# A change to a kernel

A Trainium2 kernel in Tile for eight cores. Each change is traced through the code before it is run; then its result is given, and at the end why.

## The inputs

From the reference program:

~~~python
kernel_name = 'mk_adaln_d1_jaxref_r8_9987db'
~~~

The reference program's inputs, by name, type and shape, before any split over the cores:

~~~text
L0_attn_x: bfloat16 [2, 1024, 128]
L0_attn_w_down_q: bfloat16 [64, 128]
L0_attn_w_down_kv: bfloat16 [64, 128]
L0_attn_w_up_q: bfloat16 [1024, 64]
L0_attn_w_up_k: bfloat16 [1024, 64]
L0_attn_w_up_v: bfloat16 [1024, 64]
L0_attn_w_out: bfloat16 [128, 1024]
L0_attn_ln_scale: bfloat16 [128]
L0_attn_ln_bias: bfloat16 [128]
L0_ffn_gate_w: bfloat16 [128, 8]
L0_ffn_gate_b: bfloat16 [8]
L0_ffn_w1: bfloat16 [8, 128, 512]
L0_ffn_b1: bfloat16 [8, 512]
L0_ffn_w2: bfloat16 [8, 512, 128]
L0_ffn_b2: bfloat16 [8, 128]
L0_c: bfloat16 [2, 128]
L0_wmod: bfloat16 [128, 768]
~~~

## The kernel

This version passes the check below. Lines that stand in the diff are not repeated here, as marked.

~~~python
import numpy as np
import concourse.bass as bass
from concourse import mybir
F32 = mybir.dt.float32
BF = mybir.dt.bfloat16
H16 = mybir.dt.float16
AF = mybir.ActivationFunctionType
OP = mybir.AluOpType
# ... lines 9 to 18 stand in the diff
        "L0_attn_w_up_v": ("hbm", None),
        "L0_attn_w_out": (None, "hbm"),
    }
def _rope_table():
    inv = 1.0 / 10000.0 ** (np.arange(0, 64, 2, dtype=np.float32) / 64)
    fr = np.outer(np.arange(1024, dtype=np.float32), inv)
    cos = np.concatenate([np.cos(fr), np.cos(fr)], -1)[:, ::2]
    sin = np.concatenate([np.sin(fr), np.sin(fr)], -1)[:, ::2]
    tab = np.zeros((4, 128, 512), np.float16)
    for b in range(4):
        col = np.arange(256)
        tok = 256 * b + 2 * (col % 128) + col // 128
        for p in range(128):
            d = p % 64
            tab[b, p, :256] = cos[tok, d // 2]
            tab[b, p, 256:] = sin[tok, d // 2] * (1.0 if d % 2 else -1.0)
    return tab.reshape(512, 512)
def _consts():
    c = np.zeros((128, 128 + 128 + 32), np.float16)
    c[:, :128] = np.eye(128)
    perm = np.zeros((128, 128))
    for i in range(128):
        perm[i, i ^ 1] = 1
    c[:, 128:256] = perm
    for p in range(128):
        for i in range(4):
            c[p, 256 + i * 8 + 2 * i + p // 64] = 1
    return c
def kernel(tc, ins, outs):
    nc = tc.nc
# ... lines 49 to 63 stand in the diff
        W = es.enter_context(tc.sbuf_pool(name="work", bufs=3))
        PB = es.enter_context(tc.sbuf_pool(name="pbuf", bufs=4))
# ... lines 66 to 93 stand in the diff
        wv = T([128, 4, 64], BF, "wv")
# ... lines 95 to 169 stand in the diff
            pp = pm.tile([128, 512], F32, name="m")
            pb = pp[:].bitcast(BF)
            for i in range(4):
                nc.tensor.transpose(pb[:, i * 128:(i + 1) * 128], wqk[:, i, :], idm[:])
# ... lines 174 to 339 stand in the diff
        for t in range(2):
# ... lines 341 to 431 stand in the diff
            cc.remote_dma_broadcast_einops(allf[:], fin[:], remote_sem=recv, repeat="R p f -> S p R f")
            cc.wait_inc(recv, 16, acquire=[allf[:]])
        nc.sync.dma_start(out=out[:, :, :].rearrange("b s d -> (b s) d").rearrange("(r p t) d -> p r (t d)", r=8, p=128), in_=allf[:])
~~~

## The check

Each version is built for the chip and then run in the instruction-level simulator with its race detector on. The run must end, and the outputs must be finite and agree with the reference within bounds. A version can fail by a data race, a semaphore race, a deadlock, NaN or inf, wrong values, a read of memory that it has not written, or a refusal by the build. The simulator fills memory that was never written with NaN and refuses most reads of bytes that still belong to an earlier tile. Tile gives a tile its slot at its first write; tiles of one tag take their slots in the order in which the code first writes them, while other ready work may be reordered; a deadlock over slots is found when the kernel is built. The race detector takes semaphore waits and drains, with what follows from them, as order. Queue order serves between TensorE's matmuls and transposes, except in the row-tile case below; on another engine it does not order a compute instruction's write after an earlier compute instruction's read, whatever the distance. It also counts as data races, when nothing orders them, two engines on one PSUM bank and 32-partition quadrant, reads included; two matmuls from different row tiles of one tiling mode into one bank and quadrant; and two Pool instructions in which different Q7 cores both read or both write the same 16 partitions, the cores being counted from each operand's start partition. A wait on an engine's compute instruction covers its earlier compute instructions. Most reads of SBUF or PSUM bytes last written under another tensor's name are refused, padding included.

## Change 1, to the kernel above

~~~diff
--- before.py
+++ after.py
@@ -9,10 +9,9 @@
 AX = mybir.AxisListType
 ALPHA = 0.42
 C0 = 30.0
-BIG = 1.0e30
 def input_shard_spec():
     return {
-        "L0_attn_x": ("core_a", None, None),
+        "L0_attn_x": ("core_a", ("core_b", "hbm"), None),
         "L0_c": ("core_a", None),
         "L0_attn_w_up_q": ("hbm", None),
         "L0_attn_w_up_k": ("hbm", None),
@@ -49,15 +48,7 @@
     out = outs[0]
     tab_d = nc.inline_tensor(_rope_table(), name="rope_tab")
     con_d = nc.inline_tensor(_consts(), name="con_tab")
-    mb = np.zeros((8, 8, 512), np.float32)
-    for e in range(8):
-        mb[e, e, :] = -BIG
-    import ml_dtypes
-    mb_d = nc.inline_tensor(mb.reshape(8, 4096).astype(ml_dtypes.bfloat16), name="mask_tab")
-    pid = nc.partition_id()
-    r4 = pid % 4
-    blocks = [3 - (r4 + 2) % 4, r4, (r4 + 2) % 4, 3 - r4]
-    px = nc.s_assert_within(pid + 1 - 2 * (pid % 2), 0, 7)
+    groups = [list(range(8))]
     from contextlib import ExitStack
     with ExitStack() as es:
         P = es.enter_context(tc.sbuf_pool(name="persist", bufs=1))
@@ -66,28 +57,31 @@
         ps = es.enter_context(tc.psum_pool(name="ps", bufs=2))
         po = es.enter_context(tc.psum_pool(name="po", bufs=2))
         pm = es.enter_context(tc.psum_pool(name="pm", bufs=2))
-        nc.scalar.preload_act_table_set("natural_log_exp_and_others")
         def T(shape, dt, name):
             return P.tile(shape, dt, name=name)
-        X = T([128, 4, 2, 128], BF, "X")
-        xf = ins["L0_attn_x"][:, :, :].rearrange("b s d -> (b s) d")
-        for i in range(4):
-            nc.sync.dma_start(out=X[:, i], in_=xf[bass.ds(blocks[i] * 256, 256), :].rearrange("(p t) d -> p t d", p=128))
+        X = T([128, 2, 128], BF, "X")
+        nc.sync.dma_start(out=X[:], in_=ins["L0_attn_x"][:, :, :].rearrange("b (p t) d -> p (b t) d", p=128))
         ccol = T([128, 1], BF, "ccol")
         nc.scalar.dma_start(out=ccol[:], in_=ins["L0_c"][:, :].rearrange("o d -> d o"))
         wmod = T([128, 768], BF, "wmod")
         nc.scalar.dma_start(out=wmod[:], in_=ins["L0_wmod"][:, :])
+        wd = T([128, 128], BF, "wd")
+        nc.sync.dma_start(out=wd[0:64, :], in_=ins["L0_attn_w_down_q"][:, :])
+        nc.sync.dma_start(out=wd[64:128, :], in_=ins["L0_attn_w_down_kv"][:, :])
         con = T([128, 288], H16, "con")
         nc.scalar.dma_start(out=con[:], in_=con_d[:, :])
-        wd = T([128, 128], BF, "wd")
-        nc.scalar.dma_start(out=wd[0:64, :], in_=ins["L0_attn_w_down_q"][:, :])
-        nc.scalar.dma_start(out=wd[64:128, :], in_=ins["L0_attn_w_down_kv"][:, :])
         lnsb = T([128, 2], BF, "lnsb")
-        nc.scalar.dma_start(out=lnsb[:, 0:1], in_=ins["L0_attn_ln_scale"][:].unsqueeze(1))
-        nc.scalar.dma_start(out=lnsb[:, 1:2], in_=ins["L0_attn_ln_bias"][:].unsqueeze(1))
+        nc.sync.dma_start(out=lnsb[:, 0:1], in_=ins["L0_attn_ln_scale"][:].unsqueeze(1))
+        nc.sync.dma_start(out=lnsb[:, 1:2], in_=ins["L0_attn_ln_bias"][:].unsqueeze(1))
         wqk = T([128, 4, 128], BF, "wqk")
         nc.scalar.dma_start(out=wqk[:, :, 0:64], in_=ins["L0_attn_w_up_q"][:, :].rearrange("(n p) c -> p n c", p=128))
         nc.scalar.dma_start(out=wqk[:, :, 64:128], in_=ins["L0_attn_w_up_k"][:, :].rearrange("(n p) c -> p n c", p=128))
+        nc.scalar.preload_act_table_set("natural_log_exp_and_others")
+        pid = nc.partition_id()
+        r4 = pid % 4
+        blocks = [r4, 3 - (r4 + 2) % 4, (r4 + 2) % 4, 3 - r4]
+        slots = [nc.s_assert_within(pid - r4 + b, 0, 7) for b in blocks]
+        px = slots[1]
         CS = T([128, 4, 512], H16, "CS")
         for i in range(4):
             nc.sync.dma_start(out=CS[:, i, :], in_=tab_d[bass.ds(blocks[i] * 128, 128), :])
@@ -95,75 +89,47 @@
         nc.sync.dma_start(out=wv[:], in_=ins["L0_attn_w_up_v"][:, :].rearrange("(n p) c -> p n c", p=128))
         wo = T([128, 512], BF, "wo")
         nc.sync.dma_start(out=wo[:], in_=ins["L0_attn_w_out"][:, :])
-        gw = T([128, 8], BF, "gw")
-        nc.sync.dma_start(out=gw[:], in_=ins["L0_ffn_gate_w"][:, :])
-        gbt = T([128, 8], BF, "gbt")
-        nc.sync.dma_start(out=gbt[:], in_=ins["L0_ffn_gate_b"][:].partition_broadcast(128))
-        w1 = T([128, 8, 512], BF, "w1")
-        nc.gpsimd.dma_start(out=w1[:], in_=ins["L0_ffn_w1"][:, :, :].rearrange("e d h -> d e h"))
-        w2 = T([128, 8, 4, 128], BF, "w2")
-        nc.gpsimd.dma_start(out=w2[:], in_=ins["L0_ffn_w2"][:, :, :].rearrange("e (c p) d -> p e c d", p=128))
-        mbt = T([9, 8, 512], BF, "mbt")
-        nc.gpsimd.dma_start(out=mbt[0:8], in_=mb_d[:, :].rearrange("k (e h) -> k e h", e=8))
-        nc.gpsimd.dma_start(out=mbt[8:9], in_=ins["L0_ffn_b1"][:, :].unsqueeze(0))
-        b2 = T([8, 128], BF, "b2")
-        nc.gpsimd.dma_start(out=b2[:], in_=ins["L0_ffn_b2"][:, :])
+        QK = T([128, 8, 1536], H16, "QK")
+        CK = T([128, 8, 66], H16, "CK")
+        nc.gpsimd.memset(QK[64:128, :, 0:256], -1.0)
+        nc.gpsimd.memset(QK[64:128, :, 256:512], 8.0 * C0 / 63.0)
         idh = con[:, 0:128]
         idb = T([128, 128], BF, "idb")
         nc.vector.tensor_copy(idb[:], con[:, 0:128])
         pmb = T([128, 128], BF, "pmb")
         nc.vector.tensor_copy(pmb[:], con[:, 128:256])
-        id32 = T([128, 128], F32, "id32")
-        nc.vector.tensor_copy(id32[:], con[:, 0:128])
-        sel = T([128, 4, 8], BF, "sel")
-        nc.vector.tensor_copy(sel[:].rearrange("p a b -> p (a b)"), con[:, 256:288])
         eps = T([128, 1], F32, "eps")
         nc.vector.memset(eps[:], 1e-5)
         tiny = T([128, 1], F32, "tiny")
         nc.vector.memset(tiny[:], 1e-18)
-        mc0 = T([128, 1], F32, "mc0")
-        nc.vector.memset(mc0[:], -C0)
         sl = T([128, 4], F32, "sl")
         nc.scalar.activation(sl[:, 0:1], ccol[:], AF.Exp, scale=-1.0)
         nc.vector.tensor_scalar(sl[:, 1:2], sl[:, 0:1], 1.0, None, OP.add)
         nc.vector.reciprocal(sl[:, 2:3], sl[:, 1:2])
-        nc.vector.tensor_tensor(sl[:, 3:4], sl[:, 2:3], ccol[:], OP.mult)
         sbc = T([128, 128], H16, "sbc")
-        nc.vector.tensor_copy(sbc[:], sl[:, 3:4].broadcast_to([128, 128]))
+        nc.vector.tensor_scalar(sbc[:], ccol[:].broadcast_to([128, 128]), sl[:, 2:3], None, OP.mult)
         mps = ps.tile([128, 1024], F32, name="s")
         nc.tensor.matmul(mps[:, 0:512], sbc[:], wmod[:, 0:512], start=True, stop=True)
         nc.tensor.matmul(mps[:, 512:768], sbc[:], wmod[:, 512:768], start=True, stop=True)
         MOD = T([128, 6, 128], F32, "MOD")
-        nc.vector.tensor_copy(MOD[:].rearrange("p a b -> p (a b)"), mps[:, 0:768])
         a1h = T([128, 128], H16, "a1h")
-        nc.vector.tensor_scalar(a1h[:], MOD[:, 1], 1.0, None, OP.add)
+        nc.scalar.activation(a1h[:], mps[:, 128:256], AF.Identity, bias=1.0)
         sah = T([128, 128], H16, "sah")
-        nc.vector.tensor_copy(sah[:], MOD[:, 0])
-        cb1 = T([128, 128], F32, "cb1")
-        nc.vector.tensor_scalar(cb1[:], MOD[:, 4], 1.0, None, OP.add)
-        G = []
-        for j, nm in ((2, "ga"), (5, "gb")):
-            g = T([128, 128], F32, nm)
-            s = W.tile([128, 128], F32, name="gs")
-            nc.vector.tensor_scalar(s[:], MOD[:, j], 0.0, None, OP.is_ge)
-            nc.vector.tensor_scalar(s[:], s[:], 2.0, -1.0, OP.mult, OP.add)
-            nc.vector.tensor_tensor(g[:], MOD[:, j], s[:], OP.mult)
-            nc.vector.scalar_tensor_tensor(g[:], g[:], 0.25, s[:], OP.max, OP.mult)
-            G.append(g)
-        ga, gb = G
+        nc.scalar.copy(sah[:], mps[:, 0:128])
+        nc.scalar.copy(MOD[:, 2:6].rearrange("p a b -> p (a b)"), mps[:, 256:768])
         wdp = pm.tile([128, 512], F32, name="m")
         wdpb = wdp[:].bitcast(BF)
         nc.tensor.transpose(wdpb[:, 0:128], wd[:], idb[:])
         wdT = T([128, 128], H16, "wdT")
-        nc.vector.tensor_copy(wdT[:], wdpb[:, 0:128])
+        nc.scalar.copy(wdT[:], wdpb[:, 0:128])
+        lns32 = T([128, 1], F32, "lns32")
+        nc.scalar.copy(lns32[:], lnsb[:, 0:1])
         wdTs = T([128, 128], H16, "wdTs")
-        lns32 = T([128, 1], F32, "lns32")
-        nc.vector.tensor_copy(lns32[:], lnsb[:, 0:1])
-        nc.vector.tensor_scalar(wdTs[:], wdpb[:, 0:128], lns32[:], None, OP.mult)
+        nc.scalar.activation(wdTs[:], wdpb[:, 0:128], AF.Copy, scale=lns32[:])
         cbp = pm.tile([128, 512], F32, name="m")
         nc.tensor.matmul(cbp[:, 0:1], wdT[:], lnsb[:, 1:2], start=True, stop=True)
         cbias = T([128, 1], F32, "cbias")
-        nc.vector.tensor_copy(cbias[:], cbp[:, 0:1])
+        nc.scalar.copy(cbias[:], cbp[:, 0:1])
         WT = []
         for nm, idm in (("WT", idb), ("WTs", pmb)):
             t = T([128, 512], H16, nm)
@@ -174,166 +140,277 @@
             nc.scalar.copy(t[:], pb[:, 0:512])
             WT.append(t)
         WT, WTs = WT
-        woT = T([128, 4, 128], BF, "woT")
+        def stats(src, nm):
+            st = P.tile([128, 2, 6], F32, name=nm + "s")
+            mv = P.tile([128, 2, 2], F32, name=nm + "v")
+            rs = P.tile([128, 2], F32, name=nm + "r")
+            for t in range(2):
+                nc.vector.bn_stats(st[:, t, :], src[:, t, :])
+            for t in range(2):
+                nc.vector.bn_aggr(mv[:, t, :], st[:, t, :])
+            nc.scalar.activation(rs[:], mv[:, :, 1], AF.Ln, bias=eps[:])
+            nc.scalar.activation(rs[:], rs[:], AF.Exp, scale=-0.5)
+            return mv, rs
+        H = T([128, 2, 128], H16, "H")
+        z = T([128, 2, 128], H16, "z")
+        mv, rs = stats(X, "l1")
+        for t in range(2):
+            nc.vector.tensor_scalar(z[:, t, :], X[:, t, :], mv[:, t, 0:1], rs[:, t:t + 1], OP.subtract, OP.mult)
+        nc.vector.tensor_tensor(z[:], z[:], a1h[:].unsqueeze(1).broadcast_to([128, 2, 128]), OP.mult)
+        nc.vector.tensor_tensor(H[:], z[:], sah[:].unsqueeze(1).broadcast_to([128, 2, 128]), OP.add)
+        mv, rs = stats(H, "l2")
+        n2 = T([128, 2, 128], H16, "n2")
         pp = pm.tile([128, 512], F32, name="m")
-        pb = pp[:].bitcast(BF)
-        for i in range(4):
-            nc.tensor.transpose(pb[:, i * 128:(i + 1) * 128], wo[:, i * 128:(i + 1) * 128], idb[:])
-        nc.scalar.copy(woT[:].rearrange("p a b -> p (a b)"), pb[:, 0:512])
-        WVO = T([128, 4, 128], H16, "WVO")
-        for hh in range(2):
-            rr = slice(hh * 64, hh * 64 + 64)
-            pp = pm.tile([128, 512], F32, name="m")
-            for i in range(4):
-                nc.tensor.matmul(pp[rr, i * 128:(i + 1) * 128], wv[rr, i, :], woT[rr, i, :], start=True, stop=True)
-            nc.vector.tensor_copy(WVO[rr].rearrange("p a b -> p (a b)"), pp[rr, :])
-        def ln_coef(st, n, nm):
-            m = P.tile([128, n], F32, name=nm + "m")
-            d = P.tile([128, n], F32, name=nm + "d")
-            v = P.tile([128, n], F32, name=nm + "v")
-            rs = P.tile([128, n], F32, name=nm + "r")
-            nmr = P.tile([128, n], F32, name=nm + "n")
-            nc.vector.tensor_tensor(m[:], st[:, :, 1], st[:, :, 4], OP.add)
-            nc.vector.tensor_tensor(d[:], st[:, :, 1], st[:, :, 4], OP.subtract)
-            nc.vector.tensor_tensor(v[:], st[:, :, 2], st[:, :, 5], OP.add)
-            nc.vector.tensor_tensor(d[:], d[:], d[:], OP.mult)
-            nc.vector.scalar_tensor_tensor(v[:], d[:], 32.0, v[:], OP.mult, OP.add)
-            nc.scalar.activation(v[:], v[:], AF.Ln, scale=1.0 / 128, bias=eps[:])
-            nc.scalar.activation(rs[:], v[:], AF.Exp, scale=-0.5)
-            nc.vector.scalar_tensor_tensor(nmr[:], m[:], -0.5, rs[:], OP.mult, OP.mult)
-            return rs, nmr
-        H = T([128, 8, 128], H16, "H")
-        hT = T([128, 1024], H16, "hT")
-        cT = T([128, 1024], H16, "cT")
-        CK = T([128, 8, 66], H16, "CK")
+        pb = pp[:].bitcast(H16)
+        for t in range(2):
+            nc.vector.tensor_scalar(n2[:, t, :], H[:, t, :], mv[:, t, 0:1], rs[:, t:t + 1], OP.subtract, OP.mult)
+            nc.tensor.transpose(pb[:, t * 128:(t + 1) * 128], n2[:, t, :], idh)
+        nc.gpsimd.memset(QK[64:128, :, 512:768], -1.0)
+        nc.gpsimd.memset(QK[64:128, :, 768:1024], 8.0 * C0 / 63.0)
+        nc.gpsimd.memset(QK[64:128, :, 1024:1536], -1.0)
         nc.gpsimd.memset(CK[:], 1.0)
-        Xt = X[:].rearrange("p b t d -> p (b t) d")
-        for g in range(2):
-            st = P.tile([128, 4, 6], F32, name=f"st{g}")
-            for t in range(4):
-                nc.vector.bn_stats(st[:, t, :], Xt[:, 4 * g + t, :])
-            rs, nmr = ln_coef(st, 4, f"l1{g}")
-            z = P.tile([128, 4, 128], H16, name=f"z{g}")
-            for t in range(4):
-                nc.scalar.activation(z[:, t, :], Xt[:, 4 * g + t, :], AF.Identity, scale=rs[:, t:t + 1], bias=nmr[:, t:t + 1])
-            Hg = H[:, 4 * g:4 * g + 4, :]
-            nc.vector.tensor_tensor(z[:], z[:], a1h[:].unsqueeze(1).broadcast_to([128, 4, 128]), OP.mult)
-            nc.vector.tensor_tensor(Hg, z[:], sah[:].unsqueeze(1).broadcast_to([128, 4, 128]), OP.add)
-            st = P.tile([128, 4, 6], F32, name=f"su{g}")
-            for t in range(4):
-                nc.vector.bn_stats(st[:, t, :], H[:, 4 * g + t, :])
-            rs, nmr = ln_coef(st, 4, f"l2{g}")
+        hT = T([128, 256], H16, "hT")
+        nc.vector.tensor_copy(hT[:], pb[:, 0:256])
+        cT = T([128, 4, 256], H16, "cT")
+        pp = pm.tile([128, 512], F32, name="m")
+        nc.tensor.matmul(pp[:, 0:256], wdTs[:], hT[:], start=True, stop=True)
+        nc.vector.tensor_scalar(cT[:, 0, :], pp[:, 0:256], cbias[:], None, OP.add)
+        every = T([128, 8, 256], H16, "every")
+        with tc.collective(replica_groups=groups, shared_outs=[every[:]], sems=1) as cc:
+            (recv,) = cc.sems
+            cc.remote_dma_broadcast_einops(every[:], cT[:, 0, :], remote_sem=recv, repeat="R p f -> S p R f")
+            cc.wait_inc(recv, 16, acquire=[every[:]])
+        sel = T([128, 4, 8], BF, "sel")
+        nc.vector.tensor_copy(sel[:].rearrange("p a b -> p (a b)"), con[:, 256:288])
+        def ckblock(bs):
             pp = pm.tile([128, 512], F32, name="m")
             pb = pp[:].bitcast(H16)
-            for t in range(4):
-                n2 = W.tile([128, 128], H16, name="n2")
-                nc.scalar.activation(n2[:], H[:, 4 * g + t, :], AF.Identity, scale=rs[:, t:t + 1], bias=nmr[:, t:t + 1])
-                nc.tensor.transpose(pb[:, t * 128:(t + 1) * 128], n2[:], idh)
-            cs = slice(512 * g, 512 * g + 512)
-            nc.vector.tensor_copy(hT[:, cs], pb[:, 0:512])
+            n = 2 * len(bs)
+            for j in range(n):
+                nc.tensor.transpose(pb[:, j * 64:(j + 1) * 64], cT[64:128, bs[j // 2], (j % 2) * 128:(j % 2) * 128 + 128], idh[64:128, 64:128])
+            nc.scalar.copy(CK[:, 2 * bs[0]:2 * bs[0] + n, 0:64], pb[:, 0:64 * n].rearrange("p (a b) -> p a b", a=n))
+        def unit(i, b):
+            pa = pm.tile([128, 512], F32, name="m")
+            pc = pm.tile([128, 512], F32, name="m")
+            ws = slice(128 * i, 128 * i + 128)
+            kr = slice(64, 128)
+            for w, dst in ((WT, pa), (WTs, pc)):
+                if b == 2:
+                    nc.tensor.matmul(dst[:], w[kr, ws], cT[kr, 2:4, :].rearrange("p b c -> p (b c)"), start=True, stop=True)
+                else:
+                    nc.tensor.matmul(dst[:, 0:256], w[kr, ws], cT[kr, b, :], start=True, stop=True)
+                    nc.tensor.matmul(dst[:, 256:512], w[0:64, ws], cT[0:64, b, :], start=True, stop=True)
+            t1 = W.tile([128, 512], H16, name="t1")
+            t2 = W.tile([128, 512], H16, name="t2")
+            for src, dst, o in ((pa, t1, 0), (pc, t2, 256)):
+                s3 = src[:].rearrange("p (b c) -> p b c", b=2)
+                tb = CS[:, 2:4, o:o + 256] if b == 2 else CS[:, b, o:o + 256].unsqueeze(1).broadcast_to([128, 2, 256])
+                nc.vector.tensor_tensor(dst[:].rearrange("p (b c) -> p b c", b=2), s3, tb, OP.mult)
+            for hh in range(2):
+                rr = slice(64 * hh, 64 * hh + 64)
+                nc.vector.tensor_tensor(QK[0:64, 2 * i + hh, 512 * b:512 * b + 512], t1[rr], t2[rr], OP.add)
+        def norms(b, rows, ps_o, o):
+            pp = ps.tile([128, 1024], F32, name="s")
+            for i in range(4):
+                nc.tensor.matmul(pp[:, i * 256:(i + 1) * 256], WT[rows, 128 * i:128 * i + 128], cT[rows, b, :], start=True, stop=True)
+            sq = W.tile([128, 1024], BF, name="sq")
+            nc.scalar.activation(sq[:], pp[:], AF.Square)
+            for i in range(4):
+                nc.tensor.matmul(ps_o[0:8, o:o + 256], sel[:, i, :], sq[:, i * 256:(i + 1) * 256], start=(i == 0), stop=(i == 3), skip_group_check=True)
+        kb = T([8, 1], F32, "kb")
+        def mrow(b, src):
+            lr = W.tile([8, 256], F32, name="lr")
+            nc.scalar.activation(lr[:], src, AF.Ln, bias=tiny[0:8])
+            mr = W.tile([8, 256], H16, name="mr")
+            nc.scalar.activation(mr[:], lr[:], AF.Exp, scale=0.5, bias=kb[:])
+            nc.sync.dma_start(out=QK[64:65, :, 512 * b + 256:512 * b + 512], in_=mr[:])
+        nk = po.tile([128, 512], F32, name="o")
+        nq = po.tile([128, 512], F32, name="o")
+        norms(0, slice(64, 128), nk, 0)
+        norms(0, slice(0, 64), nq, 0)
+        kss = T([8, 2], F32, "kss")
+        nc.vector.tensor_reduce(kss[:, 0:1], nk[0:8, 0:256], AX.X, OP.add)
+        nc.scalar.activation(kss[:, 1:2], kss[:, 0:1], AF.Ln, bias=tiny[0:8])
+        nc.vector.tensor_scalar(kb[:], kss[:, 1:2], 0.5, float(np.log(ALPHA / np.sqrt(256.0))), OP.mult, OP.add)
+        mrow(0, nq[0:8, 0:256])
+        ckblock([0])
+        for i in range(4):
+            unit(i, 0)
+        def after_gather():
+            for j in range(1, 4):
+                nc.vector.tensor_copy(cT[:, j, :], every[:, bass.ds(slots[j], 1), :].rearrange("p o f -> p (o f)"))
+                if j == 1:
+                    nq = po.tile([128, 512], F32, name="o")
+                    norms(1, slice(0, 64), nq, 0)
+                    mrow(1, nq[0:8, 0:256])
+            ckblock([1, 2, 3])
+        WVO = T([128, 4, 128], H16, "WVO")
+        def wvo():
+            woT = T([128, 4, 128], BF, "woT")
             pp = pm.tile([128, 512], F32, name="m")
-            nc.tensor.matmul(pp[:], wdTs[:], hT[:, cs], start=True, stop=True)
-            nc.scalar.activation(cT[:, cs], pp[:], AF.Identity, bias=cbias[:])
+            pb = pp[:].bitcast(BF)
+            for i in range(4):
+                nc.tensor.transpose(pb[:, i * 128:(i + 1) * 128], wo[:, i * 128:(i + 1) * 128], idb[:])
+            nc.vector.tensor_copy(woT[:].rearrange("p a b -> p (a b)"), pb[:, 0:512])
+            for hh in range(2):
+                rr = slice(hh * 64, hh * 64 + 64)
+                pp = pm.tile([128, 512], F32, name="m")
+                for i in range(4):
+                    nc.tensor.matmul(pp[rr, i * 128:(i + 1) * 128], wv[rr, i, :], woT[rr, i, :], start=True, stop=True)
+                nc.vector.tensor_copy(WVO[rr].rearrange("p a b -> p (a b)"), pp[rr, :])
+        gw = T([128, 8], BF, "gw")
+        gbt = T([128, 8], BF, "gbt")
+        w1 = T([128, 8, 512], BF, "w1")
+        w2 = T([128, 8, 512], BF, "w2")
+        b1 = T([128, 8, 4], BF, "b1")
+        b2 = T([8, 128], BF, "b2")
+        def moe_loads():
+            for t, n in ((w1, 8), (w2, 8)):
+                nc.gpsimd.tensor_copy(t[0:1, :, 0:1].rearrange("p e o -> p (e o)"), every[0:1, 0, 0:8])
+            nc.gpsimd.dma_start(out=gw[:], in_=ins["L0_ffn_gate_w"][:, :])
+            nc.gpsimd.dma_start(out=gbt[:], in_=ins["L0_ffn_gate_b"][:].partition_broadcast(128))
+            nc.gpsimd.dma_start(out=b1[:], in_=ins["L0_ffn_b1"][:, :].rearrange("e (p c) -> p e c", p=128))
+            nc.gpsimd.dma_start(out=b2[:], in_=ins["L0_ffn_b2"][:, :])
+            for e in range(0, 8, 2):
+                nc.gpsimd.dma_start(out=w1[:, e:e + 2, :], in_=ins["L0_ffn_w1"][e:e + 2, :, :].rearrange("e d h -> d e h"))
+                nc.gpsimd.dma_start(out=w2[:, e:e + 2, :], in_=ins["L0_ffn_w2"][e:e + 2, :, :].rearrange("e (p c) d -> p e (c d)", p=128))
+        cb1 = T([128, 128], F32, "cb1")
+        G = {}
+        id32 = T([128, 128], F32, "id32")
+        gw32 = T([128, 8], F32, "gw32")
+        b1f = T([128, 8, 4], F32, "b1f")
+        io = T([128, 8], F32, "io")
+        def late_consts():
+            nc.gpsimd.tensor_scalar(cb1[:], MOD[:, 4], 1.0, None, OP.add)
+            for j, nm in ((2, "ga"), (5, "gb")):
+                g = T([128, 128], F32, nm)
+                s = T([128, 128], F32, nm + "s")
+                nc.gpsimd.tensor_scalar(s[:], MOD[:, j], 0.0, None, OP.is_ge)
+                nc.gpsimd.tensor_scalar(s[:], s[:], 2.0, -1.0, OP.mult, OP.add)
+                nc.gpsimd.tensor_tensor(g[:], MOD[:, j], s[:], OP.mult)
+                nc.gpsimd.tensor_scalar(g[:], g[:], 0.25, None, OP.max)
+                nc.gpsimd.tensor_tensor(g[:], g[:], s[:], OP.mult)
+                G[nm] = g
+            nc.gpsimd.tensor_copy(id32[:], con[:, 0:128])
+            nc.gpsimd.iota(io[:], pattern=[[1, 8]], base=1, channel_multiplier=0, allow_small_or_imprecise_dtypes=True)
+            nc.gpsimd.tensor_copy(gw32[:], gw[:])
+            nc.gpsimd.tensor_copy(b1f[:], b1[:])
+        RI = T([128, 2, 4, 4], F32, "RI")
+        OT = T([128, 2, 4, 256], H16, "OT")
+        mine = T([128, 256], H16, "mine")
+        every2 = T([128, 8, 256], H16, "every2")
+        koff = [0, 128, 512, 640, 1024, 1152, 1280, 1408]
+        KT = {"A": [(0, 0), (0, 1), (1, 0), (1, 1)], "B": [(0, 2), (0, 3), (1, 2), (1, 3)],
+              "C": [(0, 4), (0, 5), (0, 6), (0, 7)], "D": [(1, 4), (1, 5), (1, 6), (1, 7)]}
+        steps = [(0, i, "A") for i in range(4)]
+        for half, i in ((0, 0), (1, 0), (0, 1), (1, 1), (1, 2), (1, 3), (0, 2), (0, 3)):
+            steps += [(half, i, c) for c in ("BCD" if half == 0 else "ABCD")]
+        PT = {}
+        SP = {}
+        OA = {}
+        def score(n):
+            half, i, c = steps[n]
+            sp = ps.tile([128, 1024], F32, name="s")
+            q = 512 * half + 256
+            for j, (hh, kt) in enumerate(KT[c]):
+                h = 2 * i + hh
+                nc.tensor.matmul(sp[:, j * 256:(j + 1) * 256], QK[:, h, koff[kt]:koff[kt] + 128], QK[:, h, q:q + 256], start=True, stop=True)
+            if half == 0 and c == "A":
+                pt = T([128, 1024], BF, f"ptA{i}")
+            else:
+                pt = PB.tile([128, 1024], BF, name="pt")
+            nc.scalar.activation(pt[:], sp[:], AF.Exp, scale=0.125)
+            PT[steps[n]] = pt
+        def pvs(half, i, c):
+            if c == "A":
+                OA[half, i] = po.tile([128, 512], F32, name="o")
+            oa = OA[half, i]
+            pt = PT[half, i, c]
+            for j, (hh, kt) in enumerate(KT[c]):
+                for t in range(2):
+                    g = 2 * t + hh
+                    nc.tensor.matmul(oa[:, g * 65:(g + 1) * 65], pt[:, j * 256 + t * 128:j * 256 + t * 128 + 128], CK[:, kt, 0:65], start=(c == "A" and j == 0 and t == 0), stop=(kt == 7), skip_group_check=True)
+        ON = {}
+        def pv(n):
+            half, i, c = steps[n]
+            if half == 0 and c == "A":
+                return
+            if half == 0 and c == "B":
+                pvs(half, i, "A")
+            pvs(half, i, c)
+            if c == "D":
+                ov = OA[half, i][:, 0:260].rearrange("p (g c) -> p g c", g=4)
+                nc.vector.reciprocal(RI[:, half, i, :], ov[:, :, 64])
+                on = W.tile([128, 256], H16, name="on")
+                nc.vector.tensor_tensor(on[:].rearrange("p (g c) -> p g c", g=4), ov[:, :, 0:64], RI[:, half, i, :].unsqueeze(2).broadcast_to([128, 4, 64]), OP.mult)
+                ON[half, i] = on
+        def otrans(half, i):
             pp = pm.tile([128, 512], F32, name="m")
             pb = pp[:].bitcast(H16)
-            for t in range(4):
-                k = 4 * g + t
-                nc.tensor.transpose(pb[:, t * 64:(t + 1) * 64], cT[64:128, k * 128:(k + 1) * 128], idh[64:128, 64:128])
-            nc.vector.tensor_copy(CK[:, 4 * g:4 * g + 4, 0:64], pb[:, 0:256].rearrange("p (a b) -> p a b", a=4))
-        Q = T([65, 8, 512], H16, "Q")
-        K = T([65, 8, 1024], H16, "K")
-        nc.gpsimd.memset(K[64:65], -1.0)
-        def rope(i, rows, g, dst, sq):
-            pa = pm.tile([128, 512], F32, name="m")
-            pc = pm.tile([128, 512], F32, name="m")
-            cs = slice(512 * g, 512 * g + 512)
-            ws = slice(128 * i, 128 * i + 128)
-            nc.tensor.matmul(pa[:], WT[rows, ws], cT[rows, cs], start=True, stop=True)
-            nc.tensor.matmul(pc[:], WTs[rows, ws], cT[rows, cs], start=True, stop=True)
-            t1 = W.tile([128, 2, 256], H16, name="t1")
-            t2 = W.tile([128, 2, 256], H16, name="t2")
-            if sq is not None:
-                nc.scalar.activation(sq[:], pa[:], AF.Square)
-            nc.vector.tensor_tensor(t1[:], pa[:].rearrange("p (b c) -> p b c", b=2), CS[:, 2 * g:2 * g + 2, 0:256], OP.mult)
-            nc.vector.tensor_tensor(t2[:], pc[:].rearrange("p (b c) -> p b c", b=2), CS[:, 2 * g:2 * g + 2, 256:512], OP.mult)
-            for hh in range(2):
-                rr = slice(64 * hh, 64 * hh + 64)
-                nc.vector.tensor_tensor(dst[0:64, 2 * i + hh, cs].rearrange("p (b c) -> p b c", b=2), t1[rr], t2[rr], OP.add)
-        nq = po.tile([128, 512], F32, name="o")
-        nk = po.tile([128, 512], F32, name="o")
-        for i in range(4):
-            sq = W.tile([128, 512], BF, name="sq")
-            rope(i, slice(0, 64), 0, Q, sq)
-            nc.tensor.matmul(nq[0:8, :], sel[:, i, :], sq[:], start=(i == 0), stop=(i == 3))
-        for i in range(4):
-            sq = W.tile([128, 512], BF, name="sq")
-            rope(i, slice(64, 128), 0, K, sq)
-            nc.tensor.matmul(nk[0:8, :], sel[:, i, :], sq[:], start=(i == 0), stop=(i == 3))
-        kss = T([8, 2], F32, "kss")
-        nc.vector.tensor_reduce(kss[:, 0:1], nk[0:8, :], AX.X, OP.add)
-        nc.scalar.activation(kss[:, 1:2], kss[:, 0:1], AF.Ln, bias=tiny[0:8])
-        kb = T([8, 1], F32, "kb")
-        nc.vector.tensor_scalar(kb[:], kss[:, 1:2], 0.5, float(np.log(ALPHA / np.sqrt(512.0))), OP.mult, OP.add)
-        mrow = T([8, 512], F32, "mrow")
-        nc.scalar.activation(mrow[:], nq[0:8, :], AF.Ln, bias=tiny[0:8])
-        mro = T([8, 512], H16, "mro")
-        nc.scalar.activation(mro[:], mrow[:], AF.Exp, scale=0.5, bias=kb[:])
-        nc.sync.dma_start(out=Q[64:65, :, :], in_=mro[:])
-        RI = T([128, 8, 4], F32, "RI")
-        OT = T([128, 4, 512], H16, "OT")
-        On = T([128, 4, 4, 128], H16, "On")
-        for i in range(4):
-            rope(i, slice(64, 128), 1, K, None)
-            for hh in range(2):
-                h = 2 * i + hh
-                oa = po.tile([128, 512], F32, name="o")
-                for g in range(4):
-                    sp = ps.tile([128, 1024], F32, name="s")
-                    for j in range(2):
-                        kt = 2 * g + j
-                        nc.tensor.matmul(sp[:, j * 512:(j + 1) * 512], K[:, h, kt * 128:(kt + 1) * 128], Q[:, h, :], start=True, stop=True)
-                    pt = PB.tile([128, 1024], BF, name="pt")
-                    nc.scalar.activation(pt[:], sp[:], AF.Exp, scale=0.125, bias=mc0[:])
-                    for j in range(2):
-                        kt = 2 * g + j
-                        for t in range(4):
-                            nc.tensor.matmul(oa[:, t * 65:(t + 1) * 65], pt[:, j * 512 + t * 128:j * 512 + (t + 1) * 128], CK[:, kt, 0:65], start=(kt == 0 and t == 0), stop=(kt == 7), skip_group_check=True)
-                ov = oa[:, 0:260].rearrange("p (t c) -> p t c", t=4)
-                nc.vector.reciprocal(RI[:, h, :], ov[:, :, 64])
-                nc.vector.tensor_tensor(On[:, i, :, 64 * hh:64 * hh + 64], ov[:, :, 0:64], RI[:, h, :].unsqueeze(2).broadcast_to([128, 4, 64]), OP.mult)
-            pp = pm.tile([128, 512], F32, name="m")
-            pb = pp[:].bitcast(H16)
-            for t in range(4):
-                nc.tensor.transpose(pb[:, t * 128:(t + 1) * 128], On[:, i, t, :], idh)
-            nc.vector.tensor_copy(OT[:, i, :], pb[:, 0:512])
-        acc = pm.tile([128, 512], F32, name="m")
-        n = 0
-        for i in range(4):
-            for t in range(4):
-                nc.tensor.matmul(acc[:, t * 128:(t + 1) * 128], OT[:, i, t * 128:(t + 1) * 128], WVO[:, i, :], start=(n == 0), stop=(i == 3), skip_group_check=True)
-                n += 1
-        mine = T([128, 256], H16, "mine")
-        nc.vector.tensor_copy(mine[:], acc[:, 0:256])
-        every = T([128, 8, 256], H16, "every")
-        groups = [list(range(8))]
-        with tc.collective(replica_groups=groups, shared_outs=[every[:]], sems=1) as cc:
-            (recv,) = cc.sems
-            cc.remote_dma_broadcast_einops(every[:], mine[:], remote_sem=recv, repeat="R p f -> S p R f")
-            cc.wait_inc(recv, 16, acquire=[every[:]])
+            for t in range(2):
+                nc.tensor.transpose(pb[:, t * 128:(t + 1) * 128], ON[half, i][:, t * 128:(t + 1) * 128], idh)
+            nc.vector.tensor_copy(OT[:, half, i, :], pb[:, 0:256])
+        ACC = {}
+        def proj(half, iss):
+            if iss[0] == 0:
+                ACC[half] = pm.tile([128, 512], F32, name="m") if half == 0 else po.tile([128, 512], F32, name="o")
+            for i in iss:
+                for t in range(2):
+                    nc.tensor.matmul(ACC[half][:, t * 128:(t + 1) * 128], OT[:, half, i, t * 128:(t + 1) * 128], WVO[:, i, :], start=(i == 0 and t == 0), stop=(i == 3), skip_group_check=True)
+        def send():
+            nc.vector.tensor_copy(mine[:], ACC[1][:, 0:256])
+            with tc.collective(replica_groups=groups, shared_outs=[every2[:]], sems=1) as cc:
+                (recv,) = cc.sems
+                cc.remote_dma_broadcast_einops(every2[:], mine[:], remote_sem=recv, repeat="R p f -> S p R f")
+                cc.wait_inc(recv, 16, acquire=[every2[:]])
+        ix = {s: n for n, s in enumerate(steps)}
+        fill = {}
+        def at(n, f, *a):
+            fill.setdefault(n, []).append((f, a))
+        at(ix[0, 0, "A"] + 0, after_gather)
+        at(0, unit, 0, 1)
+        at(1, unit, 0, 2)
+        at(1, moe_loads)
+        at(3, late_consts)
+        at(4, unit, 1, 1)
+        at(6, unit, 1, 2)
+        at(8, wvo)
+        at(10, unit, 2, 1)
+        at(12, unit, 2, 2)
+        at(14, unit, 3, 1)
+        at(16, unit, 3, 2)
+        for half in range(2):
+            for i in range(4):
+                if (half, i) != (0, 3):
+                    at(ix[half, i, "D"] + 1, otrans, half, i)
+        e = ix[1, 3, "D"] + 2
+        at(e, proj, 1, [0, 1, 2, 3])
+        at(e, send)
+        at(ix[0, 2, "D"] + 2, proj, 0, [0, 1, 2])
+        N = len(steps)
+        score(0)
+        score(1)
+        for n in range(N):
+            if n + 2 < N:
+                score(n + 2)
+            pv(n)
+            for f, a in fill.get(n, []):
+                f(*a)
+        otrans(0, 3)
+        proj(0, [3])
+        acc = ACC[0]
+        ga, gb = G["ga"], G["gb"]
         x2 = T([128, 2, 128], F32, "x2")
         u = T([128, 2, 128], F32, "u")
-        Hown = H[:, 2:4, :]
-        nc.vector.tensor_tensor(u[:], acc[:, 256:512].rearrange("p (t d) -> p t d", t=2), Hown, OP.add)
-        nc.vector.tensor_tensor(u[:].rearrange("p t d -> p (t d)"), u[:].rearrange("p t d -> p (t d)"), every[:, bass.ds(px, 1), :].rearrange("p o f -> p (o f)"), OP.add)
+        v = T([128, 2, 128], F32, "v")
+        nc.vector.tensor_tensor(v[:].rearrange("p t d -> p (t d)"), H[:].rearrange("p t d -> p (t d)"), every2[:, bass.ds(px, 1), :].rearrange("p o f -> p (o f)"), OP.add)
+        nc.vector.tensor_tensor(u[:], acc[:, 0:256].rearrange("p (t d) -> p t d", t=2), v[:], OP.add)
         nc.vector.tensor_tensor(u[:], u[:], ga[:].unsqueeze(1).broadcast_to([128, 2, 128]), OP.mult)
-        nc.vector.tensor_tensor(x2[:], u[:], X[:, 1], OP.add)
-        st = T([128, 2, 6], F32, "st3")
-        for t in range(2):
-            nc.vector.bn_stats(st[:, t, :], x2[:, t, :])
-        rs, nmr = ln_coef(st, 2, "l3")
+        nc.vector.tensor_tensor(x2[:], u[:], X[:], OP.add)
+        mv, rs = stats(x2, "l3")
         hf = T([128, 2, 128], F32, "hf")
         for t in range(2):
-            nc.scalar.activation(hf[:, t, :], x2[:, t, :], AF.Identity, scale=rs[:, t:t + 1], bias=nmr[:, t:t + 1])
+            nc.vector.tensor_scalar(hf[:, t, :], x2[:, t, :], mv[:, t, 0:1], rs[:, t:t + 1], OP.subtract, OP.mult)
         nc.vector.tensor_tensor(hf[:], hf[:], cb1[:].unsqueeze(1).broadcast_to([128, 2, 128]), OP.mult)
         nc.vector.tensor_tensor(hf[:], hf[:], MOD[:, 3].unsqueeze(1).broadcast_to([128, 2, 128]), OP.add)
         pp = pm.tile([128, 512], F32, name="m")
@@ -341,91 +418,84 @@
             nc.tensor.transpose(pp[:, t * 128:(t + 1) * 128], hf[:, t, :], id32[:])
         hfT = T([128, 256], F32, "hfT")
         nc.vector.tensor_copy(hfT[:], pp[:, 0:256])
-        gw32 = T([128, 8], F32, "gw32")
-        nc.vector.tensor_copy(gw32[:], gw[:])
         lp = pm.tile([128, 512], F32, name="m")
         for t in range(2):
             nc.tensor.matmul(lp[:, t * 8:(t + 1) * 8], hfT[:, t * 128:(t + 1) * 128], gw32[:], start=True, stop=True)
         L = T([128, 2, 8], F32, "L")
         nc.vector.tensor_tensor(L[:], lp[:, 0:16].rearrange("p (t e) -> p t e", t=2), gbt[:].unsqueeze(1).broadcast_to([128, 2, 8]), OP.add)
-        mx = T([128, 2], F32, "mx")
-        nc.vector.tensor_reduce(mx[:], L[:], AX.X, OP.max)
-        nc.vector.tensor_tensor(L[:], L[:], mx[:].unsqueeze(2).broadcast_to([128, 2, 8]), OP.subtract)
+        srt = T([128, 2, 8], F32, "srt")
+        for t in range(2):
+            nc.vector.max(srt[:, t, :], L[:, t, :])
+        nv = T([128, 2], F32, "nv")
+        nc.vector.tensor_scalar(nv[:], srt[:, :, 0], -1.0, None, OP.mult)
         E = T([128, 2, 8], F32, "E")
-        nc.scalar.activation(E[:], L[:], AF.Exp)
         sm = T([128, 2], F32, "sm")
-        nc.vector.tensor_reduce(sm[:], E[:], AX.X, OP.add)
+        c = T([128, 2, 8], F32, "c")
+        for t in range(2):
+            nc.scalar.activation(E[:, t, :], L[:, t, :], AF.Exp, bias=nv[:, t:t + 1], accum_out=sm[:, t:t + 1])
+            nc.vector.scalar_tensor_tensor(c[:, t, :], L[:, t, :], srt[:, t, 1:2], io[:], OP.is_ge, OP.mult)
+        nc.vector.scalar_tensor_tensor(c[:], E[:], 0.0, c[:], OP.is_gt, OP.mult)
+        rm = T([128, 2], F32, "rm")
+        nc.vector.tensor_reduce(rm[:], c[:], AX.X, OP.max)
+        oh = T([128, 2, 8], F32, "oh")
+        ws = T([128, 2], F32, "ws")
+        we = T([128, 2, 8], F32, "we")
         nc.vector.reciprocal(sm[:], sm[:])
-        nc.vector.tensor_tensor(E[:], E[:], sm[:].unsqueeze(2).broadcast_to([128, 2, 8]), OP.mult)
-        tri = T([128, 8, 8], F32, "tri")
-        nc.gpsimd.memset(tri[:], 1.0)
-        nc.gpsimd.affine_select(tri[:], tri[:], pattern=[[1, 8], [-1, 8]], compare_op=OP.is_gt, fill=0.0, base=0, channel_multiplier=0)
-        io = T([128, 8], F32, "io")
-        nc.gpsimd.iota(io[:], pattern=[[1, 8]], base=1, channel_multiplier=0, allow_small_or_imprecise_dtypes=True)
-        rk = T([128, 2, 8], F32, "rk")
-        oh = T([128, 2, 8], F32, "oh")
-        for t in range(2):
-            gt = W.tile([128, 8, 8], F32, name="gt")
-            eq = W.tile([128, 8, 8], F32, name="eq")
-            Lj = L[:, t, :].unsqueeze(1).broadcast_to([128, 8, 8])
-            Le = L[:, t, :].unsqueeze(2).broadcast_to([128, 8, 8])
-            nc.vector.tensor_tensor(gt[:], Lj, Le, OP.is_gt)
-            nc.vector.tensor_tensor(eq[:], Lj, Le, OP.is_equal)
-            nc.vector.tensor_tensor(eq[:], eq[:], tri[:], OP.mult)
-            nc.vector.tensor_tensor(gt[:], gt[:], eq[:], OP.add)
-            nc.vector.tensor_reduce(rk[:, t, :], gt[:], AX.X, OP.add)
-        nc.vector.tensor_scalar(rk[:], rk[:], 1.5, None, OP.is_lt)
-        pz = T([128, 2, 8], F32, "pz")
-        nc.vector.tensor_scalar(pz[:], E[:], 0.0, None, OP.is_gt)
-        nc.vector.tensor_tensor(rk[:], rk[:], pz[:], OP.mult)
-        nc.vector.tensor_tensor(rk[:], rk[:], io[:].unsqueeze(1).broadcast_to([128, 2, 8]), OP.mult)
-        rm = T([128, 2], F32, "rm")
-        nc.vector.tensor_reduce(rm[:], rk[:], AX.X, OP.max)
-        nc.vector.tensor_tensor(oh[:], io[:].unsqueeze(1).broadcast_to([128, 2, 8]), rm[:].unsqueeze(2).broadcast_to([128, 2, 8]), OP.is_equal)
-        ws = T([128, 2], F32, "ws")
-        nc.vector.tensor_tensor(pz[:], oh[:], E[:], OP.mult)
-        nc.vector.tensor_reduce(ws[:], pz[:], AX.X, OP.add)
+        for t in range(2):
+            nc.vector.scalar_tensor_tensor(we[:, t, :], io[:], rm[:, t:t + 1], E[:, t, :], OP.is_equal, OP.mult, accum_out=ws[:, t:t + 1])
         xs = T([128, 2, 128], H16, "xs")
         for t in range(2):
-            nc.scalar.activation(xs[:, t, :], hf[:, t, :], AF.Copy, scale=ws[:, t:t + 1])
-        ohb = T([128, 2, 9], BF, "ohb")
-        nc.vector.memset(ohb[:], 1.0)
-        nc.vector.tensor_scalar(ohb[:, :, 0:8], oh[:], -1.0, 1.0, OP.mult, OP.add)
-        ohs = T([128, 2, 8], BF, "ohs")
-        nc.vector.tensor_copy(ohs[:], oh[:])
+            nc.vector.tensor_scalar(xs[:, t, :], hf[:, t, :], ws[:, t:t + 1], sm[:, t:t + 1], OP.mult, OP.mult)
         tp = pm.tile([128, 512], F32, name="m")
         tpb = tp[:].bitcast(H16)
-        tpc = tp[:].bitcast(BF)
         for t in range(2):
             nc.tensor.transpose(tpb[:, t * 128:(t + 1) * 128], xs[:, t, :], idh)
-        for t in range(2):
-            nc.tensor.transpose(tpc[0:9, 256 + t * 128:256 + (t + 1) * 128], ohb[:, t, :], idb[:])
-            nc.tensor.transpose(tpc[0:8, 512 + t * 128:512 + (t + 1) * 128], ohs[:, t, :], idb[:])
         xsT = T([128, 256], H16, "xsT")
         nc.vector.tensor_copy(xsT[:], tpb[:, 0:256])
-        nmT = T([9, 256], BF, "nmT")
-        nc.vector.tensor_copy(nmT[:], tpc[0:9, 256:512])
+        ohs = T([128, 2, 8], BF, "ohs")
+        for t in range(2):
+            nc.vector.tensor_scalar(oh[:, t, :], io[:], rm[:, t:t + 1], None, OP.is_equal)
+        nc.vector.tensor_copy(ohs[:], oh[:])
+        tq = pm.tile([128, 512], F32, name="m")
+        tpc = tq[:].bitcast(BF)
+        for t in range(2):
+            nc.tensor.transpose(tpc[0:8, t * 128:(t + 1) * 128], ohs[:, t, :], idb[:])
         mT = T([8, 256], BF, "mT")
-        nc.vector.tensor_copy(mT[:], tpc[0:8, 512:768])
-        yp = po.tile([128, 512], F32, name="o")
-        for t in range(2):
-            nc.tensor.matmul(yp[:, t * 128:(t + 1) * 128], mT[:, t * 128:(t + 1) * 128], b2[:], start=(t == 0), stop=False, skip_group_check=True)
+        nc.scalar.copy(mT[:], tpc[0:8, 0:256])
+        ya = T([128, 2, 128], F32, "ya")
+        hds = []
+        def up(e):
+            hp = ps.tile([128, 1024], F32, name="s")
+            hd = PB.tile([128, 1024], BF, name="hd")
+            for k in range(4):
+                nc.tensor.matmul(hp[:, k * 256:(k + 1) * 256], w1[:, e, k:512:4], xsT[:], start=True, stop=True)
+            for k in range(4):
+                cs = slice(k * 256, k * 256 + 256)
+                if k % 2 == 0 or (k == 3 and e % 2 == 0):
+                    nc.scalar.activation(hd[:, cs], hp[:, cs], AF.Relu, bias=b1f[:, e, k:k + 1])
+                else:
+                    nc.vector.tensor_scalar(hd[:, cs], hp[:, cs], b1f[:, e, k:k + 1], 0.0, OP.add, OP.max)
+            hds.append(hd)
+        fin = T([128, 256], BF, "fin")
+        def down(e):
+            hd = hds[e]
+            yp = po.tile([128, 512], F32, name="o")
+            for t in range(2):
+                for k in range(4):
+                    nc.tensor.matmul(yp[:, t * 128:(t + 1) * 128], hd[:, k * 256 + t * 128:k * 256 + t * 128 + 128], w2[:, e, k * 128:(k + 1) * 128], start=(k == 0), stop=(k == 3))
+            for t in range(2):
+                nc.vector.scalar_tensor_tensor(ya[:, t, :], yp[:, t * 128:(t + 1) * 128], oh[:, t, e:e + 1], ya[:, t, :], OP.mult, OP.add)
+        up(0)
+        yb = pm.tile([128, 512], F32, name="m")
+        for t in range(2):
+            nc.tensor.matmul(yb[:, t * 128:(t + 1) * 128], mT[:, t * 128:(t + 1) * 128], b2[:], start=True, stop=True)
+        nc.scalar.copy(ya[:].rearrange("p t d -> p (t d)"), yb[:, 0:256])
         for e in range(8):
-            hp = ps.tile([128, 1024], F32, name="s")
-            for c in range(4):
-                o = hp[:, c * 256:(c + 1) * 256]
-                nc.tensor.matmul(o, w1[:, e, c * 128:(c + 1) * 128], xsT[:], start=(c % 2 == 0), stop=False, skip_group_check=True)
-                nc.tensor.matmul(o, mbt[:, e, c * 128:(c + 1) * 128], nmT[:], start=False, stop=True, skip_group_check=True)
-            hd = PB.tile([128, 1024], BF, name="hd")
-            nc.scalar.activation(hd[:, 0:512], hp[:, 0:512], AF.Relu)
-            nc.vector.tensor_scalar(hd[:, 512:1024], hp[:, 512:1024], 0.0, None, OP.max)
-            for c in range(4):
-                for t in range(2):
-                    nc.tensor.matmul(yp[:, t * 128:(t + 1) * 128], hd[:, c * 256 + t * 128:c * 256 + (t + 1) * 128], w2[:, e, c, :], start=False, stop=(e == 7 and c == 3), skip_group_check=True)
-        yt = T([128, 2, 128], F32, "yt")
-        nc.vector.tensor_tensor(yt[:], yp[:, 0:256].rearrange("p (t d) -> p t d", t=2), gb[:].unsqueeze(1).broadcast_to([128, 2, 128]), OP.mult)
-        fin = T([128, 256], BF, "fin")
-        nc.vector.tensor_tensor(fin[:], yt[:].rearrange("p t d -> p (t d)"), x2[:].rearrange("p t d -> p (t d)"), OP.add)
+            if e < 7:
+                up(e + 1)
+            down(e)
+        nc.vector.tensor_tensor(ya[:], ya[:], gb[:].unsqueeze(1).broadcast_to([128, 2, 128]), OP.mult)
+        nc.vector.tensor_tensor(fin[:], ya[:].rearrange("p t d -> p (t d)"), x2[:].rearrange("p t d -> p (t d)"), OP.add)
         allf = T([128, 8, 256], BF, "allf")
         with tc.collective(replica_groups=groups, shared_outs=[allf[:]], sems=1) as cc:
             (recv,) = cc.sems
~~~

### Trace

1. Hunks in order.
 - Head of file: `BIG` goes; the spec of `L0_attn_x` gains `("core_b", "hbm")`.
 - Setup: the mask table goes; `groups` moves up; `blocks`, `slots` and `px` are recomputed.
 - Loads: `X` shrinks to [128, 2, 128]. DMAs move between queues. `Q` and `K` become `QK` [128, 8, 1536], with rows 64-127 filled by Pool memsets.
 - Modulation: several copies move to ScalarE, reading `mps` and `wdpb`.
 - Attention: `stats`, the gather into `every`, `ckblock`, `unit`, `norms`, `mrow`, a table of `steps` with `fill`, `score`, `pvs`, `otrans`, `proj`, `send`. Tags "m", "o" and "s" have two buffers each.
 - FFN: routing by `max`, bias applied at Relu, a separate "o" tile per expert, sum in `ya`.

2. Setup indices. Does the partner slot match? For r4 = 0, 1, 2, 3, `3 - (r4 + 2) % 4` gives 1, 0, 3, 2, so `slots[1]` is pid with its low bit flipped. The removed `px` was `pid + 1 - 2 * (pid % 2)`, the same number. The own block is now `blocks[0] = r4`; before, `blocks[1] = r4` was own, read by `Hown = H[:, 2:4, :]`. The two agree. How the shard spec cuts the rows is not printed; `"b (p t) d -> p (b t) d"` with 256 rows per core fits X.

3. QK's extra rows. The contraction now runs over 128 rows. Are all written before `score`? The key columns 0:256, 512:768 and 1024:1536 get -1.0; the query columns 256:512 and 768:1024 get `8.0 * C0 / 63.0`. Row 64 of the query columns is overwritten by `mrow`. The sum is -mr - 63·(240/63) = -mr - 240, and times 0.125 it gives -mr/8 - 30, the old `bias=mc0` of -30. Rows 0-63 come from `unit`. The arithmetic holds, and Tile orders these writes and reads.

4. `unit` fills rows 0-63 of QK. Run `unit(0, 0)`: `pa` and `pc` are [128, 512] F32, 2 KiB per partition, so one bank each. `kr = slice(64, 128)`, `ws = 0:128`. With b = 0 the else branch runs:
 `nc.tensor.matmul(dst[:, 0:256], w[kr, ws], cT[kr, b, :], start=True, stop=True)`
 `nc.tensor.matmul(dst[:, 256:512], w[0:64, ws], cT[0:64, b, :], start=True, stop=True)`
 For `WT, pa` the first has its operands on partitions 64-127, 64 rows, hence the row tile starting at 64. The second has them on partitions 0-63, the row tile starting at 0. Both have 128 output columns in M, so both write partitions 0-127, all four quadrants, and both write `pa`'s single bank, at columns 0-255 and 256-511.

5. Does anything order those two? They stand next to each other in the loop, and the only reader of `pa` is the later `nc.vector.tensor_tensor(...)`, after both. No instruction of another engine lies between them that the second waits on: `cT[:, 0, :]` was complete before the first. Tile gives two TensorE instructions queue order only. The Trainium skill's PSUM page says different row tiles may not access one PSUM bank at the same time, that software must keep them apart, and that two TensorE writes from different row tiles of one tiling mode into one bank and quadrant raise the collision error. Disjoint columns do not help, since the hazard is by bank and quadrant.

6. Did the old code avoid this by shape? `rope(i, rows, g, ...)` used a single `rows` slice for one `pa`, so one bank saw one row tile per tile lifetime; the next use of the slot came after VectorE's read. `WVO` uses both row halves, but `pp = pm.tile(...)` stands inside the `hh` loop, and the outputs are `pp[rr, ...]`, different partitions. So the new pairing exists only in `unit`. It recurs in `pc` with `WTs`, and for every i with b = 0 and b = 1, sixteen pairs in all. With b = 2 only `kr` is used over 512 columns, which is clean.

7. `norms`. Does it mix row tiles? Each call takes one `rows` and its own "s" tile; nk and nq are separate "o" tiles, and the `sel` matmuls use all 128 rows. Clean.

8. Slots. Could the build stop on a deadlock first? For "o": nk, nq, then the nq of `after_gather`, then `OA[0, 0]` at n = 4, all read out soon. Late in the loop, n = 26 opens `OA[0, 2]`, n = 27 opens `ACC[1]`, which `send` copies out, and n = 29 opens `OA[0, 3]`. Two slots suffice, since `OA[0, 2]` ends at n = 28 and `ACC[1]` needs only the `OT` written by then. For "m": `ACC[0]` opens at n = 30 and stays, and `otrans(0, 3)` takes the other slot; its copy frees it. `unit` takes two, both read at once by VectorE. For "s": `score(n + 2)` reuses the slot of n, whose Exp needs only a free `pt`. For "pt", four buffers, A tiles of half 0 being persistent.

9. Order of use. `score(4)`, that is (0, 0, B), is written at n = 2 and needs `unit(0, 1)`, filled at n = 0. `score(5)` at n = 3 needs `unit(0, 2)`, at n = 1. `score(11)`, (0, 1, B), at n = 9 needs `unit(1, 1)`, at 4. `score(18)`, (1, 2, A), at n = 16 needs `unit(2, 1)`, at 10. `score(22)` at n = 20 needs the units at 14 and 16. `score(31)`, (0, 3, D), comes at n = 29. Every read follows its write in the code.

10. Operand rules. Pool touches only SBUF in `late_consts` (`MOD`, `con`, `gw`, `b1`). In the QK add, `t1[rr]` and `t2[rr]` start in the same quadrant. VectorE's other new operations on PSUM, such as the final `acc` add and the `ya` sum, take one PSUM tensor each; `ov` and `RI` likewise. `ya` is first written by the `yb` copy, before `down(0)`. No refusal appears here.

11. PSUM budget: "s" 2 × 2 banks, "o" 2, "m" 2, eight in all. SBUF gains QK's 24,576 bytes per partition and two gather buffers of 4,096, while removing `Q`, `K`, `mbt` and others.

12. Weighing. The build has no cycle or illegal operand in the printed lines. The one fault found is the pair in step 4: two consecutive matmuls of different row tiles into one bank and all its quadrants, with nothing between them on any schedule. The values would probably be right by queue order in the simulator, but the race detector is expected to report the first `unit(0, 0)` pair. Forecast: a data race on PSUM.

Verdict before the run: it fails with a data race (chance of passing: 7 in 100).

### Result

The version failed with a data race.

~~~text
concourse.bass_interp.WorkerRaceCondition: Worker process crashed during simulation: 2 (exit code 1), 3 (exit code 1), 4 (exit code 1), 5 (exit code 1), 6 (exit code 1), 7 (exit code 1), 8 (exit code 1)
Worker 2 raised bass_rust.PsumBankConflict: PSUM bank conflict (core 1): PE WRITE(m_393) and the earlier PE WRITE(m_393) both use PSUM bank 7, partitions 0-31, and nothing orders them: the earlier instruction is PE instruction #52 and engine PE is only synchronized with PE instructions through #30. PSUM collision: two Tensor Engine matmuls from different row tiles (stationary operands at SBUF partitions 64 and 0, tiling mode 64x128) write the same PSUM bank quadrant (partitions 0-127 and 0-127) without ordering. The PE array runs different row tiles of one tiling mode concurrently; on trn2 thi [cut]
Prior Instruction I-395 :  PE Matmult out=[dt.float32@m_393_set:[[512, 128], [1, 256]]] in=[dt.float16@cT_343_set+65536:[[1024, 64], [1, 256]], dt.float16@WT_293_set+32768:[[512, 64], [1, 128]]] start_tensor_calc=True stop_tensor_calc=True tile_size=(64, 128) tile_position=(64, 0) ldweights=False  layer=timed_kernel
Current Instruction I-396 :  PE Matmult out=[dt.float32@m_393_set+256:[[512, 128], [1, 256]]] in=[dt.float16@cT_343_set:[[1024, 64], [1, 256]], dt.float16@WT_293_set:[[512, 64], [1, 128]]] start_tensor_calc=True stop_tensor_calc=True tile_size=(64, 128) tile_position=(0, 0) ldweights=False  update:S[PE_88]+=2 layer=timed_kernel
Prior Instruction Traceback:
File "kernel.py", line 238, in kernel
unit(i, 0)
File "kernel.py", line 201, in unit
nc.tensor.matmul(dst[:, 0:256], w[kr, ws], cT[kr, b, :], start=True, stop=True)
~~~

## Trying a fix

Step 5 found this fault: in `unit(0, 0)` the message's I-395, tile_position (64, 0), and I-396, (0, 0), both write `m_393` in bank 7. One repair is one row tile per bank, for b = 0 and b = 1, in both of the banks that each `unit` takes.

~~~diff
--- before.py
+++ after.py
@@ -195,19 +195,24 @@
             ws = slice(128 * i, 128 * i + 128)
             kr = slice(64, 128)
-            for w, dst in ((WT, pa), (WTs, pc)):
+            for w, dst, o in ((WT, pa, 0), (WTs, pc, 256)):
                 if b == 2:
                     nc.tensor.matmul(dst[:], w[kr, ws], cT[kr, 2:4, :].rearrange("p b c -> p (b c)"), start=True, stop=True)
                 else:
-                    nc.tensor.matmul(dst[:, 0:256], w[kr, ws], cT[kr, b, :], start=True, stop=True)
-                    nc.tensor.matmul(dst[:, 256:512], w[0:64, ws], cT[0:64, b, :], start=True, stop=True)
+                    nc.tensor.matmul(pa[:, o:o + 256], w[kr, ws], cT[kr, b, :], start=True, stop=True)
+                    nc.tensor.matmul(pc[:, o:o + 256], w[0:64, ws], cT[0:64, b, :], start=True, stop=True)
             t1 = W.tile([128, 512], H16, name="t1")
             t2 = W.tile([128, 512], H16, name="t2")
             for src, dst, o in ((pa, t1, 0), (pc, t2, 256)):
                 s3 = src[:].rearrange("p (b c) -> p b c", b=2)
-                tb = CS[:, 2:4, o:o + 256] if b == 2 else CS[:, b, o:o + 256].unsqueeze(1).broadcast_to([128, 2, 256])
+                tb = CS[:, 2:4, o:o + 256] if b == 2 else CS[:, b, :].rearrange("p (b c) -> p b c", b=2)
                 nc.vector.tensor_tensor(dst[:].rearrange("p (b c) -> p b c", b=2), s3, tb, OP.mult)
             for hh in range(2):
                 rr = slice(64 * hh, 64 * hh + 64)
-                nc.vector.tensor_tensor(QK[0:64, 2 * i + hh, 512 * b:512 * b + 512], t1[rr], t2[rr], OP.add)
+                if b == 2:
+                    nc.vector.tensor_tensor(QK[0:64, 2 * i + hh, 512 * b:512 * b + 512], t1[rr], t2[rr], OP.add)
+                else:
+                    for k, tt in enumerate((t1, t2)):
+                        qo = 512 * b + 256 * k
+                        nc.vector.tensor_tensor(QK[0:64, 2 * i + hh, qo:qo + 256], tt[rr, 0:256], tt[rr, 256:512], OP.add)
         def norms(b, rows, ps_o, o):
             pp = ps.tile([128, 1024], F32, name="s")
~~~

For b below 2, `pa` holds only key products and `pc` only query products, so each bank sees one row tile; slot reuse waits for VectorE. Each half, times cosine and sine and then added, gives the same sums. Two "m" banks per unit remain, so no new slot cycle arises. The added risk is a wrong offset. A later fault that the early race hid, in the collectives or the experts, weighs more. Chance of passing: 73 in 100.

The patched version passed the check.

The build and the simulator's check bear out the forecast: no slot cycle, no wrong offset, and no later fault appeared; it was not run on a chip. The patch cures the fault without adding a wait. It gives up the single 512-column add per head for b = 0 and 1, now two of 256. "Each bank sees one row tile" holds only within one tile's lifetime, since the "m" slots serve other row ranges too.

## Why change 1 failed

The rule that decides the case stands in the message and in the Trainium skill's PSUM page: queue order does not separate different row tiles of one tiling mode in one bank and quadrant. Before the change, `rope` took one `rows` range for both of its tiles, so no tile mixed row tiles, and a slot was reused only after its reader.

A chip has the same hazard: the page gives error 1004 as measured at four or more fp32 columns per matmul, and these have 256. This kernel was not run there.

The trace in hindsight. The forecast of the change was right, and steps 4 and 5 decided it. The sixteen pairs of step 6 recount: 4 values of i, 2 of b, 2 tiles.

Step 11 is false in that SBUF gains "two gather buffers of 4,096": the earlier kernel already held `every = T([128, 8, 256], H16, "every")`, so of the gather buffers only `every2`, 4,096 bytes, is added.

Step 9 is false in "`score(22)` at n = 20 needs the units at 14 and 16": step 22 is (1, 3, A), which reads key columns 0:256 and query columns 768:1024, so of those two it needs only `unit(3, 1)`, at 14. `unit(3, 2)`, at 16, is first needed by `score(24)`, (1, 3, C), written at n = 22; the order still holds.

Step 8 is too broad in "`score(n + 2)` reuses the slot of n": at n = 0 `norms(1, ...)` in `after_gather` takes an "s" tile between `score(2)` and `score(3)`, so `score(3)` follows `score(2)` in its slot and `score(4)` follows `norms`. No deadlock comes of it.

The shard rows in step 2 rested on an unprinted rule. The patched version keeps that layout and the fill order, which settles those doubts for the simulator. The failing version was itself built and reached the simulator, so its slots did not deadlock.

To carry over. When a rewrite packs matmuls with different operand row ranges into one PSUM tile, check the start partition of each stationary operand: different row tiles of one tiling mode whose outputs share a 32-partition quadrant need separate banks, or a wait or an explicit drain between them, even at disjoint columns and issued back to back.
